# A change to a kernel

A Trainium2 kernel in raw Bass. Each change is traced through the code before it is run; then its result is given, and at the end why.

## The inputs

From the reference program:

~~~python
kernel_name = 'mk_cond_resid_d2_seqx_r2_08221c'
_drawn_inputs = setup_inputs
def setup_inputs(seed: int=0):
    np.random.seed(seed)
    _w = jnp.asarray
    def _rec_inputs():
        import jax
        import jax.numpy as jnp
        _rk = jax.random.key(seed)
        x = -0.0003929 + 0.9999 * jax.random.normal(jax.random.fold_in(_rk, 1), (4, 1024, 1024), jnp.float32)
        _lenS = 1024 - jax.random.randint(jax.random.fold_in(_rk, 7), (4,), 0, max(1, 1024 // 4) + 1, jnp.int32)
        _lenS2 = 1024 - jax.random.randint(jax.random.fold_in(_rk, 8), (4,), 0, max(1, 1024 // 4) + 1, jnp.int32)
        cond_2048 = 0.00782532 + 1.00527 * jax.random.normal(jax.random.fold_in(_rk, 11), (4, 1024), jnp.float32)
        return (x, cond_2048)
    x, cond_2048 = _rec_inputs()
    def _L0_cond_setup():
        import jax, jax.numpy as jnp
        import numpy as np
        HEADS = 16
        EPS = 1e-06
        def _rms_norm(x, g):
            xf = x.astype(jnp.float32)
            y = xf * jax.lax.rsqrt(jnp.mean(xf * xf, axis=-1, keepdims=True) + EPS)
            return y.astype(x.dtype) * g
        key = jax.random.key(seed)
        ks = jax.random.split(key, 6)
        b, n, dim, emb_dim = (4, 1024, 1024, 1024)
        d_head = dim // HEADS
        return {'x': jax.random.normal(ks[0], (b, n, dim), jnp.float32), 'emb': jax.random.normal(ks[1], (b, 1, emb_dim), jnp.float32), 'W_emb': jax.random.normal(ks[2], (emb_dim, 2 * dim), jnp.float32) * emb_dim ** (-0.5), 'b_emb': jnp.zeros((2 * dim,), jnp.float32), 'g_norm': jnp.ones((dim,), jnp.float32), 'W_qkv': jax.random.normal(ks[3], (dim, 3 * dim), jnp.float32) * dim ** (-0.5), 'g_q': jnp.ones((d_head,), jnp.float32), 'g_k': jnp.ones((d_head,), jnp.float32), 'W_out': jax.random.normal(ks[4], (dim, dim), jnp.float32) * dim ** (-0.5)}
    _L0_cond_all = _L0_cond_setup()
    _L0_cond_in = {k: v for k, v in _L0_cond_all.items() if k in ('W_emb', 'b_emb', 'g_norm', 'W_qkv', 'g_q', 'g_k', 'W_out')}
    del _L0_cond_all
    def _L1_cond_setup():
        import jax, jax.numpy as jnp
        import numpy as np
        key = jax.random.key(seed)
        k1, k2, k3 = jax.random.split(key, 3)
        B, L, D, K = (4, 2048, 1024, 4)
        x = jax.random.normal(k1, (B, L, D), dtype=jnp.float32)
        w = jax.random.normal(k2, (K, 1, D), dtype=jnp.float32) * 0.1
        b = jax.random.normal(k3, (D,), dtype=jnp.float32) * 0.1
        return {'x': x, 'w': w, 'b': b}
    _L1_cond_all = _L1_cond_setup()
    _L1_cond_in = {k: v for k, v in _L1_cond_all.items() if k in ('b',)}
    del _L1_cond_all
    return {'x': x, 'cond_2048': cond_2048, 'L0_cond_W_emb': _L0_cond_in['W_emb'], 'L0_cond_b_emb': _L0_cond_in['b_emb'], 'L0_cond_g_norm': _L0_cond_in['g_norm'], 'L0_cond_W_qkv': _L0_cond_in['W_qkv'], 'L0_cond_g_q': _L0_cond_in['g_q'], 'L0_cond_g_k': _L0_cond_in['g_k'], 'L0_cond_W_out': _L0_cond_in['W_out'], 'L1_cond_b': _L1_cond_in['b']}
def setup_inputs(seed=0):
    import zlib
    import numpy as np
    out = dict(_drawn_inputs(seed))
    spreads = {'L0_cond_b_emb': (0.0, 0.1),
     'L0_cond_g_norm': (1.0, 0.578),
     'L0_cond_g_q': (1.0, 0.6),
     'L0_cond_g_k': (1.0, 0.6)}
    factors = {}
    for name, (base, spread) in spreads.items():
        noise = np.random.default_rng([zlib.crc32(name.encode()), seed]).standard_normal(out[name].shape)
        drawn = base * np.exp(spread * noise) if base else spread * noise
        out[name] = jnp.asarray(drawn.astype(out[name].dtype))
    for name, factor in factors.items():
        out[name] = (out[name] * factor).astype(out[name].dtype)
    return out
~~~

## The kernel

This version passes the check below. Parts that the changes do not touch are left out, as marked.

~~~python
from contextlib import ExitStack
import numpy as np
import concourse.bass as bass
from concourse import mybir
P = 128
F32 = mybir.dt.float32
F16 = mybir.dt.float16
U32 = mybir.dt.uint32
I32 = mybir.dt.int32
ALU = mybir.AluOpType
ACT = mybir.ActivationFunctionType
AX = mybir.AxisListType
RMAX = bass.bass_isa.ReduceOp.max
EPS = 1e-6
DH = 64
# ... lines 16 to 19 left out
QK_UP = 64.0
# ... lines 21 to 23 left out
def need(eng, sem, count):
    if isinstance(count, int) and count <= 0:
        return
    eng.wait_ge(sem, count)
def dims(x, W_qkv):
    B, N, D = x.shape
    K = D // P
    assert N == D and K == 8 and B == 4 and W_qkv.shape == (D, 3 * D)
    return B, N, D, K
FRONT = 4
LATE = 24600
def late_chunk(late, c, K):
    size = K * 2 * 6 * DH
    return late[:, (c - FRONT) * size:(c - FRONT + 1) * size].rearrange("p (h s n) -> p h s n", h=K, s=2)
def bass_cond_attention_conv(nc, x, cond, W_emb, b_emb, g_norm, W_qkv, g_q, g_k, W_out, b_conv, out):
    B, N, D, K = dims(x, W_qkv)
    U = B * K
    with ExitStack() as ctx:
        def sb(name, shape, dt):
            return ctx.enter_context(nc.sbuf_tensor(name, shape, dt))
        def sem(name):
            return ctx.enter_context(nc.semaphore(name))
        const = dict(
            eye32=sb("eye32", [P, P], F32), eye16=sb("eye16", [P, P], F16),
            wo=sb("wo", [P, K, 2, D], F16),
            eps_u=sb("eps_u", [P, U], F32),
# ... lines 50 to 53 left out
            g_qk=sb("g_qk", [P, DH], F32),
            l_scale=sb("l_scale", [P, 1], F32),
            taps=sb("taps", [P, B, K], F32), conv_b=sb("conv_b", [P, K], F32),
            power=sb("power", [P, 4 * K], F32),
            mod_two=sb("mod_two", [P, B], F32),
        )
        shared = dict(
            w_sb=sb("w_sb", [P, K, 2, 6 * DH], F16),
            pT=sb("pT", [P, 8, 2 * K, P], F16),
            late=sb("late", [P, LATE], F16),
# ... lines 64 to 71 stand in the diff
        o_dram = nc.dram_tensor("o_dram", [B * (K // 2) * K, P, 4 * P], F16, kind="Internal").ap()
        mod_dram = nc.dram_tensor("mod_dram", [B, 2, K, P], F32, kind="Internal").ap()
        prepare(nc, const, shared, w_dram, x, cond, W_emb, b_emb, g_norm, W_qkv, g_q, g_k, b_conv)
        main(nc, const, shared, w_dram, mod_dram, xn_dram, o_dram, x, W_qkv, W_out, out)
def prepare(nc, const, shared, w_dram, x, cond, W_emb, b_emb, g_norm, W_qkv, g_q, g_k, b_conv):
# ... lines 77 to 83 stand in the diff
        def psum(name, shape, dt):
# ... lines 85 to 123 stand in the diff
        small_c = sem("small_c")
        emb_mm = sem("emb_mm")
# ... lines 126 to 128 left out
        wq_lo = sem("wq_lo")
        top_in = sem("top_in")
        top_all = sem("top_all")
        x_sq = sem("x_sq")
        x_ms = sem("x_ms")
        emb_v = W_emb.rearrange("(c p) n -> c p n", p=P)
        wq_v = W_qkv.rearrange("(c p) n -> c p n", p=P)
        x_t = x.rearrange("b n d -> (b n) d")
# ... lines 137 to 143 stand in the diff
            return wq_raw[:, c % 3, j * D:(j + 1) * D].rearrange("p (g h d) -> p g h d", h=2, d=DH)
        @block.sync
        def _(sp):
            def keep_wq(c):
# ... lines 148 to 179 stand in the diff
            nc.gpsimd.memset(const["power"][:], -0.5)
            nc.gpsimd.memset(const["carry"][:], 1.0).then_inc(eye, 1)
            pool.wait_ge(eye, 2)
            nc.gpsimd.affine_select(out=const["eye32"][:], in_=const["eye32"][:], compare_op=ALU.not_equal,
                                    fill=1.0, base=0, pattern=[[-1, P]], channel_multiplier=1).then_inc(eye, 1)
# ... lines 185 to 211 stand in the diff
        @block.tensor
        def _(pe):
            pe.wait_ge(small_in, 64)
            pe.wait_ge(eyed, 1)
            nc.tensor.transpose(ps_s[:, 0:rows], small[:], const["eye32"][0:rows, 0:rows]).then_inc(small_t, 1)
            pe.wait_ge(small_c, 1)
            cT = smallT[:, 0:B * K].rearrange("p (b c) -> p c b", c=K)
            nc.tensor.matmul(ps_t[:, 0:2 * K * B], const["eye32"][0:B, 0:P], const["eye32"][0:B, 8:8 + 2 * K * B],
                             start=True, stop=False)
            for c in range(K):
                pe.wait_ge(emb_in[c % 2], 16 * (c // 2 + 1))
                for m in range(2 * K):
                    last = nc.tensor.matmul(ps_t[:, m * B:(m + 1) * B], emb_w[:, c % 2, m * P:(m + 1) * P], cT[:, c, :],
# ... lines 225 to 238 stand in the diff
            def step(ins):
                steps[0] += 1
# ... lines 241 to 249 left out
            def scale_of(c):
                v.wait_ge(wq_in[c % 3], 16 * (c // 3 + 1))
                step(nc.vector.tensor_reduce(wq_max[:, c:c + 1], wq_raw[:, c % 3, :], axis=AX.X, op=ALU.max,
                                             apply_absolute_value=True))
                power_of_two(wq_two[:, c:c + 1], wq_max[:, c:c + 1])
# ... lines 255 to 270 stand in the diff
            v.wait_ge(eyed, 1)
            step(nc.vector.tensor_tensor(
                const["sel"][:].rearrange("p (h d) -> p h d", d=DH),
                const["eye32"][0:4, 0:2].rearrange("p (h a) -> p h a", a=1).to_broadcast([4, 2, DH]),
# ... lines 275 to 279 left out
            v.wait_ge(g_in, 32)
            step(nc.vector.tensor_tensor(const["g_qk"][:], gq[:, 0, :], gq[:, 1, :], ALU.mult))
            step(nc.vector.tensor_reduce(gmax[:, 0:1], const["g_qk"][:], axis=AX.X, op=ALU.max,
                                         apply_absolute_value=True))
            power_of_two(gmax[:, 1:2], gmax[:, 0:1])
            step(nc.vector.reciprocal(gmax[:, 2:3], gmax[:, 1:2]))
            step(nc.vector.tensor_scalar(const["g_qk"][:], const["g_qk"][:], gmax[:, 2:3], None, ALU.mult))
            step(nc.vector.tensor_scalar(const["l_scale"][:], gmax[:, 1:2], DH ** -0.5 / QK_UP ** 2, None, ALU.mult))
            for c in range(1, K):
# ... lines 289 to 296 stand in the diff
                smallT[:, row_embb:row_g].rearrange("p (m a) -> p m a", a=1).to_broadcast([P, 2 * K, B]), ALU.add))
            step(nc.vector.tensor_scalar(mod[:, 0], ssT[:, 0:K, :], 1.0, None, ALU.add))
            step(nc.vector.tensor_tensor(
                mod[:, 0], mod[:, 0],
                smallT[:, row_g:row_cb].rearrange("p (m a) -> p m a", a=1).to_broadcast([P, K, B]), ALU.mult))
            step(nc.vector.tensor_copy(mod[:, 1], ssT[:, K:2 * K, :]))
            for i in range(2):
                step(nc.vector.tensor_tensor(
                    mod[:, i], mod[:, i], wq_two[:].rearrange("p (m a) -> p m a", a=1).to_broadcast([P, K, B]),
                    ALU.mult))
            for b in range(B):
# ... lines 308 to 314 stand in the diff
            step(nc.vector.tensor_scalar(tmpb[:, 0], twoi[:, 0:B], X_UP, None, ALU.mult))
            for i in range(2):
                step(nc.vector.tensor_tensor(
# ... lines 318 to 323 stand in the diff
            step(nc.vector.tensor_scalar(tmpb[:, 2], tmpb[:, 2], EPS / down ** 2 / QK_UP ** 2, None, ALU.mult))
            step(nc.vector.tensor_copy(by_unit("eps_u"), column(tmpb[:, 2])))
            v.wait_ge(mod_t, 1)
            nc.vector.tensor_copy(shared["mod_rows"][:], ps_s[0:B * 2 * K, 0:P]).then_inc(mod_c, 1)
def main(nc, const, shared, w_dram, mod_dram, xn_dram, o_dram, x, W_qkv, W_out, out):
    B, N, D, K = dims(x, W_qkv)
# ... lines 330 to 332 left out
    KH = K // 2
# ... lines 334 to 337 left out
    INV_UP = 2.0 ** 22
    x_t = x.rearrange("b n d -> (b n) d")
# ... lines 340 to 346 stand in the diff
        def psum(name, shape, dt):
            return ctx.enter_context(nc.psum_tensor(name, shape, dt))
        def sem(name):
            return ctx.enter_context(nc.semaphore(name))
        xn_sb = sb("xn_sb", [P, K, 2 * K, P], F16)
        stage = sb("stage", [P, 2, 2 * KH, 3 * DH], F32)
        x_in = sb("x_in", [P, D], F32)
        qk_pair = sb("qk_pair", [P, 2, 2, KH, 2 * DH], F16)
# ... lines 355 to 370 left out
        ms = sb("ms", [P, 4 * KH], F32)
        rs = sb("rs", [P, 4 * KH], F32)
# ... lines 373 to 386 left out
        misc = psum("misc", [P, 512], F32)
# ... lines 388 to 396 left out
        wo_all = sem("wo_all")
        wo_scale = sem("wo_scale")
# ... lines 399 to 404 stand in the diff
        x_pw = sem("x_pw")
        x_mul = sem("x_mul")
# ... lines 407 to 412 left out
        qkv_ev = sem("qkv_ev")
        h_sq = sem("h_sq")
        h_ss = sem("h_ss")
        h_ms = sem("h_ms")
        h_pw = sem("h_pw")
        h_n = sem("h_n")
        h_hi = sem("h_hi")
        h_lo = sem("h_lo")
        v_hi = sem("v_hi")
        v_lo = sem("v_lo")
        h_tr = sem("h_tr")
        h_ev = sem("h_ev")
        k_ev = sem("k_ev")
# ... lines 426 to 488 left out
        first_x = [pT[:, i].rearrange("p c n -> p (c n)").bitcast(F32) for i in range(K)]
        first_pair = [p_pair[:, i] for i in range(4)]
        square = x_in
# ... lines 492 to 514 left out
        def _(sp):
# ... lines 516 to 523 left out
            def load_x(v):
                need(sp, x_lo, v)
                passed()
                sp.wait_ge(h_ss, 2 * (v - K) + 2)
                passed()
                sp.dma_start(x_in[:], x_t[bass.ds(v * P, P), :]).then_inc(x_ld, 16)
            def transpose_x(v, pair_, xT_, done):
                sp.wait_ge(x_lo, v + 1)
                passed()
                sp.dma_start_transpose(xT_, pair_.rearrange("p a n -> p (a n)")).then_inc(done, 16)
# ... lines 534 to 544 left out
                sp.wait_ge(x_st, 16 * (v - K))
                sp.sem_inc(x_st, 16)
# ... lines 547 to 554 stand in the diff
                             w_dram[bass.ds(w % K, 1), :, cs].rearrange("a p c s n -> (a p) (c s n)")
# ... lines 556 to 562 stand in the diff
                sp.wait_ge(x_st, 16 * ((b - 1) * K + t + 1))
                sp.dma_start(xn_sb[:, t].rearrange("p c n -> p (c n)"), xn_dram[(b - 1) * K + t]
# ... lines 565 to 575 left out
                sp.dma_start(o_dram[bass.ds((u // K) * (NG * K) + g * K + u % K, 1)].rearrange("a p n -> (a p) n"),
                             oT_pair[:].rearrange("p s n -> p (s n)")).then_inc(o_st, 16)
# ... lines 578 to 584 stand in the diff
                sp.dma_start(oT_in[:].rearrange("p c s n -> p c (s n)"),
                             o_dram[bass.ds(T * (K // 2), K)].rearrange("c p n -> p c n")).then_inc(oT_ld, 16)
            def x_block(T, par):
                return x_t[bass.ds((T - par) * P, QG), par * HN:(par + 1) * HN].rearrange("(a p) n -> p a n", p=P)
# ... lines 589 to 594 left out
            def store_out(T, par, hh):
                sp.wait_ge(f_ev, 2 * T + hh + 1)
                passed()
                cols = (4 * par + 2 * hh) * P
# ... lines 599 to 606 left out
            def load_last_xr(i):
# ... lines 608 to 614 left out
                elif i == 4:
                    sp.wait_ge(h_ss, 2 * U)
# ... lines 617 to 689 left out
                            load_xn(u // K + 1, t)
# ... lines 691 to 703 stand in the diff
            in_units(unit, sp, load_rows)
# ... lines 705 to 717 left out
        def _(pe):
            def score(u, p, par):
                need(pe, exp_done, slot(u, 2 * p))
                if p == 0:
                    pe.wait_ge(h_ev, 3 * u + 2)
                    pe.wait_ge(k_ev, u + 1)
# ... lines 724 to 764 left out
            def project(w, t, q0, q1, fins=None):
                if q0 == 0:
# ... lines 767 to 770 left out
                        pe.wait_ge(y_ev, 2 * fins + t + 1)
# ... lines 772 to 779 stand in the diff
                        last = nc.tensor.matmul(proj[:, t % 2, 0:6 * DH], xn_sb[:, t, i * K + c, :], w_sb[:, c, j, :],
# ... lines 781 to 783 left out
            def stacks(w, hf, j, bank, free):
                pe.wait_ge(h_hi, 2 * w + hf + 1)
                pe.wait_ge(h_lo, 2 * w + hf + 1)
# ... lines 787 to 792 left out
                last.then_inc(h_tr, 1)
# ... lines 794 to 836 left out
            def keep_clock(count):
                for _ in range(count):
                    nc.tensor.matmul(proj[:, 0, :], const["eye16"][:], const["eye16"][:, 0:1].to_broadcast([P, 512]),
                                     start=True, stop=True)
            def unit(u, par, qkv, xs, outs, fins):
# ... lines 842 to 844 left out
                for p in range(K):
                    if qkv and not outs and p == 7:
                        pe.wait_ge(qkv_ev, K * w + 7)
# ... lines 848 to 894 left out
                    if qkv and not outs and p == 5:
                        stacks(w, 0, 0, misc[:], (qkv_ev, 0))
                        stacks(w, 0, 1, proj[:, 1, :], (qkv_ev, K * w + 8))
            keep_clock(14)
            for t in range(K):
                project(0, t, 0, 4)
# ... lines 901 to 907 stand in the diff
            attend(U - 1, 2, 1, 1)
# ... lines 909 to 928 left out
        def _(act):
# ... lines 930 to 938 left out
            def high(u, p, h):
# ... lines 940 to 942 left out
                nc.scalar.activation(p_pair[:, s % 4, 0, :], prob[:, h, :], ACT.Copy).then_inc(hi_done, 1)
            def read_projection(w, t):
                hf = t // KH
                act.wait_ge(qkv_mm, K * w + t + 1)
                if t % KH == 0:
                    need(act, h_lo, 2 * (w - 1) + hf + 1)
                    need(act, v_lo, 2 * (w - 1) + hf + 1)
                nc.scalar.activation(stage[:, hf, 2 * (t % KH):2 * (t % KH) + 2, :],
                                     proj[:, t % 2, 0:6 * DH].rearrange("p (h n) -> p h n", h=2), ACT.Copy,
                                     scale=QKV_DOWN).then_inc(qkv_ev, 1)
            def squares(w, hf, free):
                act.wait_ge(qkv_ev, K * w + (hf + 1) * KH)
                need(act, h_ss, 2 * w + hf)
                need(act, *free)
                nc.scalar.activation(square[:].rearrange("p (t n) -> p t n", n=2 * DH),
                                     stage[:, hf, :, 0:2 * DH], ACT.Square).then_inc(h_sq, 1)
            def high_halves(w, hf):
                act.wait_ge(h_n, 2 * (2 * w + hf) + 2)
                need(act, h_tr, 4 * w + 2 * hf)
                for j in range(2):
                    last = nc.scalar.activation(
                        qk_pair[:, j, 0].rearrange("p t (h d) -> p (t h) d", d=DH),
                        stage[:, hf, :, j * DH:(j + 1) * DH], ACT.Copy)
                last.then_inc(h_hi, 1)
            def high_values(w, par, hf):
                act.wait_ge(qkv_ev, K * w + (hf + 1) * KH)
                need(act, pv_done, NG * (w - 1))
                nc.scalar.activation(v_pair[:, par, 2 * KH * hf:2 * KH * (hf + 1), 0:DH],
                                     stage[:, hf, :, 2 * DH:3 * DH], ACT.Copy).then_inc(v_hi, 1)
            def read_stacks(w, par, hf, j, count, bank, done=h_ev):
                act.wait_ge(h_tr, 4 * w + count + 1)
                nc.scalar.activation(stack[:, par, 2 * j:2 * j + 2, hf * HN:(hf + 1) * HN],
                                     bank.bitcast(F16).rearrange("p (a n) -> p a n", a=2),
                                     ACT.Copy).then_inc(done, 1)
            def x_square(v, i, ring, buffer, loaded, dump, free):
                act.wait_ge(*loaded)
                need(act, *free)
                need(act, x_ms, v - K - ring + 1)
                need(act, x_sq, v - K)
                nc.scalar.activation(dump, buffer, ACT.Square, accum_out=msx[:, i, 0:1]).then_inc(x_sq, 1)
# ... lines 983 to 1116 left out
                        scaled_eye(U - K)
            for v in range(K):
# ... lines 1119 to 1137 stand in the diff
            scales = U - K + 2
# ... lines 1139 to 1163 left out
        def _(pool):
            def half_power(w, hf):
                pool.wait_ge(h_ms, 2 * w + hf + 1)
                need(pool, h_n, 2 * (2 * w + hf))
                nc.gpsimd.tensor_tensor(rs[:], ms[:], const["power"][:, 0:4 * KH], ALU.pow).then_inc(h_pw, 1)
            def half_low(w, hf):
                pool.wait_ge(h_hi, 2 * w + hf + 1)
                for j in range(2):
                    last = nc.gpsimd.tensor_tensor(
                        qk_pair[:, j, 1].rearrange("p t (h d) -> p (t h) d", d=DH),
                        stage[:, hf, :, j * DH:(j + 1) * DH],
                        qk_pair[:, j, 0].rearrange("p t (h d) -> p (t h) d", d=DH), ALU.subtract)
                last.then_inc(h_lo, 1)
            def low_values(w, par, hf):
                pool.wait_ge(v_hi, 2 * w + hf + 1)
                vp = v_pair[:, par, 2 * KH * hf:2 * KH * (hf + 1), :]
                nc.gpsimd.tensor_tensor(vp[:, :, DH:2 * DH], stage[:, hf, :, 2 * DH:3 * DH], vp[:, :, 0:DH],
                                        ALU.subtract).then_inc(v_lo, 1)
            def x_power(v, i, ring):
                pool.wait_ge(x_ms, v - K + 1)
                need(pool, x_mul, v - ring + 1)
                nc.gpsimd.tensor_tensor(msx[:, i, 2:3], msx[:, i, 1:2], const["power"][:, 0:1],
                                        ALU.pow).then_inc(x_pw, 1)
            def x_low(v, buffer, pair_):
                pool.wait_ge(x_hi, v + 1)
                nc.gpsimd.tensor_tensor(pair_[:, 1], buffer, pair_[:, 0], ALU.subtract).then_inc(x_lo, 1)
            def o_lower(u, g):
                pool.wait_ge(o_hi, NG * u + g + 1)
                nc.gpsimd.tensor_tensor(o_half(u, g, 1), oT[:], o_half(u, g, 0), ALU.subtract).then_inc(o_low, 1)
            def unit(u, par, qkv, xs, outs, fins):
                w, v = u + 1, u + K
                begun = not (static(u) and u == 0)
                for p in range(K):
# ... lines 1197 to 1212 left out
                    if p == 6 and qkv:
                        half_low(w, 1)
                        low_values(w, 1 - par, 1)
                    if p == 7:
                        o_lower(u, 1)
# ... lines 1218 to 1227 stand in the diff
        @block.vector
        def _(dve):
            def maximum(u, p, h):
# ... lines 1231 to 1236 left out
                nc.vector.tensor_scalar(bias[:, s:s + 1], neg[:, s:s + 1], const["l_scale"][:, 0:1], P_SHIFT,
                                        ALU.mult, ALU.add).then_inc(bias_done, 1)
            def low(u, p, h):
                s = 2 * p + h
                dve.wait_ge(hi_done, slot(u, s) + 1)
                nc.vector.tensor_tensor(p_pair[:, s % 4, 1, :], prob[:, h, :], p_pair[:, s % 4, 0, :],
                                        ALU.subtract).then_inc(lo_done, 1)
            def read_keys(w, par):
                dve.wait_ge(h_tr, 4 * w + 3)
                nc.vector.tensor_copy(stack[:, par, 2:4, HN:2 * HN],
                                      misc[:].bitcast(F16).rearrange("p (a n) -> p a n", a=2)).then_inc(k_ev, 1)
            def sums(w, hf):
                n = 2 * w + hf
                dve.wait_ge(h_sq, n + 1)
                nc.vector.tensor_reduce(ms[:], square[:].rearrange("p (t d) -> p t d", d=DH), axis=AX.X,
                                        op=ALU.add).then_inc(h_ss, 1)
                dve.wait_ge(h_ss, n + 1)
                nc.vector.tensor_scalar(ms[:], ms[:], 1.0 / (DH * QK_UP ** 2), const["eps_u"][:, bass.ds(w, 1)],
                                        ALU.mult, ALU.add).then_inc(h_ms, 1)
            def normalise(w, hf):
                n = 2 * w + hf
                dve.wait_ge(h_pw, n + 1)
                qk_ = stage[:, hf, :, 0:2 * DH].rearrange("p t (j d) -> p t j d", d=DH)
                r_ = rs[:].rearrange("p (t j a) -> p t j a", j=2, a=1).to_broadcast([P, 2 * KH, 2, DH])
                nc.vector.tensor_tensor(qk_, qk_, r_, ALU.mult).then_inc(h_n, 1)
                dve.wait_ge(h_n, 2 * n + 1)
                q_ = stage[:, hf, :, 0:DH]
                g_ = const["g_qk"][:].rearrange("p (a d) -> p a d", a=1).to_broadcast([P, 2 * KH, DH])
                nc.vector.tensor_tensor(q_, q_, g_, ALU.mult).then_inc(h_n, 1)
            def x_mean(v, i, ring):
                dve.wait_ge(x_sq, v - K + 1)
                need(dve, x_pw, v - K - ring + 1)
                nc.vector.tensor_scalar(msx[:, i, 1:2], msx[:, i, 0:1], 1.0 / D, EPS, ALU.mult,
                                        ALU.add).then_inc(x_ms, 1)
            def x_multiply(v, i, buffer):
# ... lines 1272 to 1277 left out
                nc.vector.scalar_tensor_tensor(out=buffer, in0=buffer, scalar=rs_, in1=rows[:, 0],
                                               op0=ALU.mult, op1=ALU.mult).then_inc(x_mul, 1)
            def x_shift(v, buffer):
                dve.wait_ge(x_mul, v + 1)
                nc.vector.tensor_tensor(buffer, buffer, rows[:, 1], ALU.add).then_inc(x_mod, 1)
            def first_low(v):
                dve.wait_ge(x_hi, v + 1)
                nc.vector.tensor_tensor(first_pair[v % 4][:, 1], first_x[v], first_pair[v % 4][:, 0],
                                        ALU.subtract).then_inc(x_lo, 1)
            def wo_maximum(c):
                dve.wait_ge(wo_in[c // 2], 32)
                own = wo_raw[c][:, c * P:(c + 1) * P]
                nc.vector.tensor_tensor(own, own, const["eye32"][:], ALU.add).then_inc(wo_eye, 1)
# ... lines 1291 to 1293 left out
            def wo_maxima():
                dve.wait_ge(wo_mx, K)
                nc.vector.tensor_reduce(wo_top[:, 0:1], wo_max[:], axis=AX.X, op=ALU.max).then_inc(wo_rows, 1)
# ... lines 1297 to 1345 left out
            def convolve(T, par, hh, i):
# ... lines 1347 to 1357 left out
                nc.vector.tensor_scalar(y_[:, m, 0:H], ends[:, c, :], const["carry"][:, bass.ds(T, 1)], None,
                                        ALU.mult).then_inc(halo, 1)
                for k in range(TAPS - 1, -1, -1):
                    if k == TAPS - 1:
                        nc.vector.tensor_scalar(acc_[:, m, :], y_[:, m, k:k + QG], const["taps"][:, k, c:c + 1],
                                                const["conv_b"][:, c:c + 1], ALU.mult, ALU.add).then_inc(cv, 1)
# ... lines 1364 to 1366 left out
                    else:
                        dve.wait_ge(cv, 4 * n + TAPS - 1 - k)
                        nc.vector.scalar_tensor_tensor(out=acc_[:, m, :], in0=y_[:, m, k:k + QG],
                                                       scalar=const["taps"][:, k, c:c + 1], in1=acc_[:, m, :],
                                                       op0=ALU.mult, op1=ALU.add).then_inc(cv, 1)
# ... lines 1372 to 1432 left out
            for v in range(K):
                x_multiply(v, 0, first_x[v])
                if v:
# ... lines 1436 to 1444 stand in the diff
            for T in range(U - K - 1, U):
                for hh in range(2):
# ... lines 1447 to 1467 left out
~~~

## The check

Each version is built for the chip and then run in the instruction-level simulator with its race detector on. The run must end, and the outputs must be finite and agree with the reference within bounds. A version can fail by a data race, a semaphore race, a deadlock, NaN or inf, wrong values, a read of memory that it has not written, or a refusal by the build. The simulator fills memory that was never written with NaN and refuses most reads of bytes that still belong to an earlier tile.

## Change 1, to the kernel above

~~~diff
--- before.py
+++ after.py
@@ -64,8 +64,8 @@
             rows=sb("rows", [P, 2, D], F32),
             x_rs=sb("x_rs", [P, K], F32),
             mod_rows=sb("mod_rows", [B * 2 * K, P], F32),
-            w0_in=[sem(f"w0_in{c}") for c in range(K)],
-            late_out=[sem(f"late_out{c}") for c in range(FRONT, K)],
+            w0_in=sem("w0_in"), first_out=sem("first_out"),
+            late_out=[sem(f"late_out{i}") for i in range(2)],
         )
         w_dram = nc.dram_tensor("w_dram", [K, P, K, 2, 6 * DH], F16, kind="Internal").ap()
         xn_dram = nc.dram_tensor("xn_dram", [U - K, P, K * 2 * P], F16, kind="Internal").ap()
@@ -77,7 +77,7 @@
     B, N, D, K = dims(x, W_qkv)
     rows = B * K + 4 * K
     row_embb, row_g, row_cb = B * K, B * K + 2 * K, B * K + 3 * K
-    w0_in, late_out = shared["w0_in"], shared["late_out"]
+    w0_in, late_out, first_out = shared["w0_in"], shared["late_out"], shared["first_out"]
     with ExitStack() as ctx:
         def sb(name, shape, dt):
             return ctx.enter_context(nc.sbuf_tensor(name, shape, dt))
@@ -85,39 +85,40 @@
             return ctx.enter_context(nc.psum_tensor(name, shape, dt))
         def sem(name):
             return ctx.enter_context(nc.semaphore(name))
-        small = sb("small", [rows, P], F32)
-        smallT = sb("smallT", [P, rows], F32)
         emb_w = sb("emb_w", [P, 2, 2 * D], F32)
         wq_raw = sb("wq_raw", [P, 3, 3 * D], F32)
-        wq_pair = sb("wq_pair", [P, 2, K, 2, 6 * DH], F16)
-        dump = sb("dump", [P, D], F16)
-        ssT = sb("ssT", [P, 2 * K, B], F32)
-        mod = sb("mod", [P, 2, K, B], F32)
-        wide = sb("wide", [P, B, 2, K], F32)
-        gq = sb("gq", [P, 2, DH], F32)
-        wq_max = sb("wq_max", [P, K], F32)
-        wq_two = sb("wq_two", [P, K], F32)
+        wq_pair = sb("wq_pair", [P, 3, K, 2, 6 * DH], F16)
         wq_inv = sb("wq_inv", [P, K], F32)
         x_ss = sb("x_ss", [P, K], F32)
-        top = sb("top", [P, B], F32)
-        topr = sb("topr", [P, B], F32)
         twoi = sb("twoi", [P, B], F32)
-        gmax = sb("gmax", [P, 4], F32)
         tmpb = sb("tmpb", [P, 3, B], F32)
         ps_mod = psum("ps_mod", [P, 2 * D], F32)
         ps_t = psum("ps_t", [P, 512], F32)
         ps_s = psum("ps_s", [P, 512], F32)
         two = const["mod_two"]
+        dump = shared["rows"][:, 0].bitcast(F16)[:, 0:D]
+        spare = shared["rows"][:, 1]
+        small = spare[0:rows, 0:P]
+        smallT = spare[:, 128:128 + rows]
+        gq = spare[:, 256:384].rearrange("p (i d) -> p i d", i=2)
+        ssT = spare[:, 384:448].rearrange("p (m b) -> p m b", b=B)
+        mod = spare[:, 448:512].rearrange("p (i k b) -> p i k b", i=2, k=K)
+        wide = spare[:, 512:576].rearrange("p (b i k) -> p b i k", b=B, i=2)
+        wq_max = spare[:, 576:576 + K]
+        wq_two = spare[:, 592:592 + K]
+        top = spare[:, 608:608 + B]
+        topr = spare[:, 616:616 + B]
+        gmax = spare[:, 624:628]
         small_in = sem("small_in")
         g_in = sem("g_in")
         emb_in = [sem(f"emb_in{i}") for i in range(2)]
         wq_in = [sem(f"wq_in{i}") for i in range(3)]
-        x_in = [sem(f"x_in{c}") for c in range(K // 2)]
+        x_in = [sem(f"x_in{i}") for i in range(2)]
         mod_done = sem("mod_done")
         mod_t = sem("mod_t")
         mod_c = sem("mod_c")
         mod_bc = sem("mod_bc")
-        wq_out = [sem(f"wq_out{i}") for i in range(FRONT)]
+        wq_out = sem("wq_out")
         eye = sem("eye")
         eyed = sem("eyed")
         small_t = sem("small_t")
@@ -137,7 +138,7 @@
         first_x = [shared["pT"][:, i].rearrange("p c n -> p (c n)").bitcast(F32) for i in range(K)]
         block = ctx.enter_context(nc.Block())
         def pair_of(c):
-            return wq_pair[:, c % 2] if c < FRONT else late_chunk(shared["late"], c, K)
+            return wq_pair[:, c % 3] if c < FRONT else late_chunk(shared["late"], c, K)
         def by_head(c, s, j):
             return pair_of(c)[:, :, s, :].rearrange("p g (h j d) -> p g h j d", h=2, j=3)[:, :, :, j, :]
         def raw_by_head(c, j):
@@ -148,32 +149,42 @@
                 sp.wait_ge(wq_hi, 3 * (c + 1))
                 sp.wait_ge(wq_lo, c + 1)
                 sp.dma_start(shared["w_sb"][:, c].rearrange("p s n -> p (s n)"),
-                             pair_of(c)[:, 0].rearrange("p s n -> p (s n)")).then_inc(w0_in[c], 16)
+                             pair_of(c)[:, 0].rearrange("p s n -> p (s n)")
+                             ).then_inc(w0_in if c else first_out, 16)
                 sp.dma_start(w_dram[:, :, c].rearrange("h p s n -> p h (s n)"),
                              pair_of(c).rearrange("p h s n -> p h (s n)")
-                             ).then_inc(wq_out[c] if c < FRONT else late_out[c - FRONT], 16)
+                             ).then_inc((wq_out if c else first_out) if c < FRONT else late_out[0], 16)
             sp.dma_start(small[0:B * K, :], cond.rearrange("b (c p) -> (b c) p", p=P)).then_inc(small_in, 16)
             sp.dma_start(small[row_embb:row_g, :], b_emb.rearrange("(c p) -> c p", p=P)).then_inc(small_in, 16)
             sp.dma_start(small[row_g:row_cb, :], g_norm.rearrange("(c p) -> c p", p=P)).then_inc(small_in, 16)
             sp.dma_start(small[row_cb:rows, :], b_conv.rearrange("(c p) -> c p", p=P)).then_inc(small_in, 16)
-            for c in range(K):
+            def load_wq(c):
                 need(sp, wq_lo, c - 2)
                 sp.dma_start(wq_raw[:, c % 3, :], wq_v[c]).then_inc(wq_in[c % 3], 16)
-                if c == 0:
-                    sp.dma_start(gq[:, 0, :], g_q.rearrange("(a d) -> a d", a=1).to_broadcast([P, DH])
-                                 ).then_inc(g_in, 16)
-                    sp.dma_start(gq[:, 1, :], g_k.rearrange("(a d) -> a d", a=1).to_broadcast([P, DH])
-                                 ).then_inc(g_in, 16)
+            def load_emb(c):
                 need(sp, emb_mm, c - 1)
                 sp.dma_start(emb_w[:, c % 2, :], emb_v[c]).then_inc(emb_in[c % 2], 16)
-                if 2 <= c < 6:
-                    for v in (2 * c - 4, 2 * c - 3):
-                        sp.dma_start(first_x[v], x_t[v * P:(v + 1) * P, :]).then_inc(x_in[v // 2], 16)
-                if c >= 3:
-                    keep_wq(c - 3)
-            keep_wq(K - 3)
-            for c in range(FRONT):
-                sp.wait_ge(wq_out[c], 16)
+            load_wq(0)
+            sp.dma_start(gq[:, 0, :], g_q.rearrange("(a d) -> a d", a=1).to_broadcast([P, DH])).then_inc(g_in, 16)
+            sp.dma_start(gq[:, 1, :], g_k.rearrange("(a d) -> a d", a=1).to_broadcast([P, DH])).then_inc(g_in, 16)
+            load_wq(1)
+            load_emb(0)
+            load_wq(2)
+            load_emb(1)
+            load_emb(2)
+            for c in range(3, K):
+                load_wq(c)
+                if c == 3:
+                    keep_wq(0)
+                if c >= 4:
+                    for v in (2 * c - 8, 2 * c - 7):
+                        sp.dma_start(first_x[v], x_t[v * P:(v + 1) * P, :]).then_inc(x_in[v // 4], 16)
+                if c + 1 < K:
+                    load_emb(c + 1)
+            for c in range(1, K - 2):
+                keep_wq(c)
+            sp.wait_ge(first_out, 32)
+            sp.wait_ge(wq_out, 48)
         @block.gpsimd
         def _(pool):
             nc.gpsimd.memset(const["eye32"][:], 0.0).then_inc(eye, 1)
@@ -185,27 +196,26 @@
             nc.gpsimd.memset(const["carry"][:].rearrange("p (b k) -> p b k", k=K)[:, :, 0:2], 0.0).then_inc(eye, 1)
             pool.wait_ge(eye, 4)
             nc.gpsimd.tensor_copy(const["eye16"][:], const["eye32"][:]).then_inc(eyed, 1)
+            pool.wait_ge(top_in, 1)
+            nc.gpsimd.partition_all_reduce(topr[:], top[:], P, RMAX).then_inc(top_all, 1)
             pool.wait_ge(x_ms, 1)
             nc.gpsimd.tensor_tensor(shared["x_rs"][:], x_ss[:], const["power"][:, 0:K], ALU.pow)
-            pool.wait_ge(top_in, 1)
-            nc.gpsimd.partition_all_reduce(topr[:], top[:], P, RMAX).then_inc(top_all, 1)
         @block.scalar
         def _(act):
             def x_square(v):
-                act.wait_ge(x_in[v // 2], 32)
+                act.wait_ge(x_in[v // 4], 64)
                 need(act, x_sq, v)
                 nc.scalar.activation(dump[:], first_x[v], ACT.Square, accum_out=x_ss[:, v:v + 1]).then_inc(x_sq, 1)
             for c in range(K):
                 act.wait_ge(wq_scaled, c + 1)
-                if 2 <= c < FRONT:
-                    act.wait_ge(wq_out[c - 2], 16)
-                    act.wait_ge(w0_in[c - 2], 16)
+                if c == 3:
+                    act.wait_ge(first_out, 32)
                 for j in range(3):
                     nc.scalar.activation(by_head(c, 0, j), raw_by_head(c, j), ACT.Copy,
                                          scale=wq_inv[:, c:c + 1]).then_inc(wq_hi, 1)
-                if 3 <= c < 7:
-                    x_square(2 * c - 6)
-                    x_square(2 * c - 5)
+                if c >= K - 2:
+                    for v in range(4 * (c - K + 2), 4 * (c - K + 3)):
+                        x_square(v)
             for i in range(2):
                 act.wait_ge(mod_bc, i + 1)
                 nc.scalar.activation(shared["rows"][:, i], ps_mod[:, i * D:(i + 1) * D], ACT.Copy)
@@ -225,14 +235,14 @@
                                             start=False, stop=(c == K - 1 and m == 2 * K - 1))
                 last.then_inc(emb_mm, 1)
             pe.wait_ge(mod_done, 1)
+            nc.tensor.transpose(ps_s[0:B * 2 * K, 0:P], wide.rearrange("p b i k -> p (b i k)"),
+                                const["eye32"][:]).then_inc(mod_t, 1)
             for i in range(2):
                 for k in range(K):
                     last = nc.tensor.matmul(ps_mod[:, i * D + k * P:i * D + (k + 1) * P],
                                             wide[:, 0, i, k:k + 1].to_broadcast([P, P]), const["eye32"][:],
                                             start=True, stop=True)
                 last.then_inc(mod_bc, 1)
-            nc.tensor.transpose(ps_s[0:B * 2 * K, 0:P], wide[:].rearrange("p b i k -> p (b i k)"),
-                                const["eye32"][:]).then_inc(mod_t, 1)
         @block.vector
         def _(v):
             steps = [0]
@@ -255,16 +265,17 @@
                 step(nc.vector.reciprocal(wq_inv[:, c:c + 1], wq_two[:, c:c + 1]))
                 nc.vector.tensor_scalar(wq_inv[:, c:c + 1], wq_inv[:, c:c + 1], W_UP, None,
                                         ALU.mult).then_inc(wq_scaled, 1)
-            def lows_of(c):
+            def lows_of(c, parts=range(3)):
                 v.wait_ge(wq_scaled, c + 1)
-                for j in range(3):
+                for j in parts:
                     v.wait_ge(wq_hi, 3 * c + j + 1)
                     for h in range(2):
                         last = nc.vector.scalar_tensor_tensor(
                             out=by_head(c, 1, j)[:, :, h, :], in0=raw_by_head(c, j)[:, :, h, :],
                             scalar=wq_inv[:, c:c + 1], in1=by_head(c, 0, j)[:, :, h, :],
                             op0=ALU.mult, op1=ALU.subtract)
-                last.then_inc(wq_lo, 1)
+                if j == 2:
+                    last.then_inc(wq_lo, 1)
             v.wait_ge(small_t, 1)
             nc.vector.tensor_copy(smallT[:], ps_s[:, 0:rows]).then_inc(small_c, 1)
             v.wait_ge(small_c, 1)
@@ -289,8 +300,6 @@
                 scale_of(c)
                 if c < K - 1:
                     lows_of(c - 1)
-            v.wait_ge(x_sq, K)
-            nc.vector.tensor_scalar(x_ss[:], x_ss[:], 1.0 / D, EPS, ALU.mult, ALU.add).then_inc(x_ms, 1)
             v.wait_ge(emb_mm, K)
             step(nc.vector.tensor_tensor(
                 ssT[:], ps_t[:, 0:2 * K * B].rearrange("p (m b) -> p m b", b=B),
@@ -308,7 +317,7 @@
                 step(nc.vector.tensor_reduce(top[:, b:b + 1], mod[:, :, :, b], axis=AX.XY, op=ALU.max,
                                              apply_absolute_value=True))
             nc.vector.memset(gmax[:, 3:4], 0.0).then_inc(top_in, 1)
-            lows_of(K - 2)
+            lows_of(K - 2, range(1))
             v.wait_ge(top_all, 1)
             power_of_two(two[:], topr[:])
             step(nc.vector.reciprocal(twoi[:], two[:]))
@@ -318,6 +327,9 @@
                     wide[:, :, i, :].rearrange("p b k -> p k b"), mod[:, i],
                     tmpb[:, 0].rearrange("p (a b) -> p a b", a=1).to_broadcast([P, K, B]), ALU.mult))
             nc.vector.memset(gmax[:, 3:4], 1.0).then_inc(mod_done, 1)
+            lows_of(K - 2, range(1, 3))
+            v.wait_ge(x_sq, K)
+            nc.vector.tensor_scalar(x_ss[:], x_ss[:], 1.0 / D, EPS, ALU.mult, ALU.add).then_inc(x_ms, 1)
             lows_of(K - 1)
             down = 1.0 / (X_UP * W_UP * QKV_DOWN)
             step(nc.vector.tensor_tensor(tmpb[:, 2], twoi[:, 0:B], twoi[:, 0:B], ALU.mult))
@@ -340,7 +352,7 @@
     out_t = out.rearrange("b n d -> (b n) d")
     wo_v = W_out.rearrange("(c p) n -> c p n", p=P)
     w_sb, pT, rows, late = (shared[name] for name in ("w_sb", "pT", "rows", "late"))
-    w0_in, late_out = shared["w0_in"], shared["late_out"]
+    w0_in, late_out, first_out = shared["w0_in"], shared["late_out"], shared["first_out"]
     with ExitStack() as ctx:
         def sb(name, shape, dt):
             return ctx.enter_context(nc.sbuf_tensor(name, shape, dt))
@@ -399,6 +411,12 @@
         wo_hi = sem("wo_hi")
         wo_lo = sem("wo_lo")
         y_made = sem("y_made")
+        a_sq = sem("a_sq")
+        a_ss = sem("a_ss")
+        a_ms = sem("a_ms")
+        a_pw = sem("a_pw")
+        a_n = sem("a_n")
+        a_hi = sem("a_hi")
         x_ld = sem("x_ld")
         x_sq = sem("x_sq")
         x_ms = sem("x_ms")
@@ -547,8 +565,8 @@
             def load_w(w, i):
                 need(sp, qkv_mm, K * w)
                 if w == 1:
-                    for c in range(K - FRONT):
-                        sp.wait_ge(late_out[c], 16)
+                    for i_ in range(2):
+                        sp.wait_ge(late_out[i_], 32)
                 passed()
                 cs = slice(i * K // 4, (i + 1) * K // 4)
                 sp.dma_start(w_sb[:, cs].rearrange("p c s n -> p (c s n)"),
@@ -556,7 +574,7 @@
                              ).then_inc(w_in[i], 16)
             def load_wo(c):
                 if c == K - 1:
-                    sp.wait_ge(late_out[2], 16)
+                    sp.wait_ge(late_out[1], 32)
                 sp.dma_start(wo_raw[c], wo_v[c]).then_inc(wo_in[c // 2], 16)
             def load_xn(b, t):
                 sp.wait_ge(qkv_mm, K * (b * K - 1) + t + 1)
@@ -578,7 +596,7 @@
             def load_oT(T):
                 need(sp, op_mm, 2 * T)
                 if T == 0:
-                    sp.wait_ge(late_out[2], 16)
+                    sp.wait_ge(late_out[1], 32)
                 passed()
                 sp.wait_ge(o_st, 16 * (NG * (T + K - 1) + 2))
                 passed()
@@ -691,13 +709,13 @@
             sp.dma_start(mod_dram.rearrange("b i k p -> (b i k) p"), shared["mod_rows"][:]).then_inc(mod_out, 16)
             for c in range(K - 2, K):
                 sp.dma_start(w_sb[:, c].rearrange("p s n -> p (s n)"),
-                             late_chunk(late, c, K)[:, 0].rearrange("p s n -> p (s n)")).then_inc(w0_in[c], 16)
+                             late_chunk(late, c, K)[:, 0].rearrange("p s n -> p (s n)")).then_inc(w0_in, 16)
             for v in range(K):
                 transpose_x(v, first_pair[v % 4], xn_sb[:, v], xn_in[v])
             for c in range(K - 2, K):
                 sp.dma_start(w_dram[:, :, c].rearrange("h p s n -> p h (s n)"),
                              late_chunk(late, c, K).rearrange("p h s n -> p h (s n)")
-                             ).then_inc(late_out[c - FRONT], 16)
+                             ).then_inc(late_out[1], 16)
             for i in range(4):
                 load_w(1, i)
             load_x(K)
@@ -772,8 +790,11 @@
                     if static(w) and w % K == 0:
                         pe.wait_ge(xn_in[t], 16 * (w // K + 1))
                 for c in range(2 * q0, 2 * q1):
-                    if t == 0 and w == 0:
-                        pe.wait_ge(w0_in[c], 16)
+                    if t == 0 and w == 0 and c == 0:
+                        pe.wait_ge(first_out, 32)
+                        pe.wait_ge(w0_in, 16 * (K - 1))
+                    elif w == 0:
+                        pass
                     elif t == 0 and c % 2 == 0:
                         pe.wait_ge(w_in[c // 2], 16 * w)
                     for i, j in ((0, 0), (0, 1), (1, 0)):
@@ -901,7 +922,7 @@
             stacks(0, 0, 0, misc[:], (qkv_ev, 0))
             stacks(0, 0, 1, proj[:, 1, :], (qkv_ev, K))
             pe.wait_ge(qkv_ev, K - 1)
-            keep_clock(30)
+            keep_clock(14)
             stacks(0, 1, 1, misc[:], (h_ev, 1))
             stacks(0, 1, 0, proj[:, 0, :], (qkv_ev, K - 1))
             in_units(unit, pe)
@@ -1119,19 +1140,33 @@
                 x_high(v, first_x[v], first_pair[v % 4], (xn_in[v - 4], 16) if v >= 4 else (x_mod, 0))
                 if v >= 4:
                     read_projection(0, v - 4)
+            def head_squares(t0, t1, done):
+                act.wait_ge(qkv_ev, KH + t1)
+                act.wait_ge(h_ss, 1)
+                nc.scalar.activation(square[:].rearrange("p (t n) -> p t n", n=2 * DH)[:, 2 * t0:2 * t1],
+                                     stage[:, 1, 2 * t0:2 * t1, 0:2 * DH], ACT.Square).then_inc(done, 1)
+            def head_high(t0, t1, ready, count, done):
+                act.wait_ge(ready, count)
+                need(act, h_tr, 2)
+                for j in range(2):
+                    last = nc.scalar.activation(
+                        qk_pair[:, j, 0, t0:t1].rearrange("p t (h d) -> p (t h) d", d=DH),
+                        stage[:, 1, 2 * t0:2 * t1, j * DH:(j + 1) * DH], ACT.Copy)
+                last.then_inc(done, 1)
             squares(0, 0, (x_lo, 0))
-            for t in range(KH, K):
-                if t == K - 1:
-                    high_halves(0, 0)
-                    high_values(0, 0, 0)
-                read_projection(0, t)
-            squares(0, 1, (h_ss, 1))
-            for c in range(2):
-                act.wait_ge(late_out[c], 16)
+            read_projection(0, KH)
+            read_projection(0, KH + 1)
+            high_halves(0, 0)
+            read_projection(0, KH + 2)
+            head_squares(0, KH - 1, a_sq)
+            high_values(0, 0, 0)
+            read_projection(0, KH + 3)
+            head_squares(KH - 1, KH, h_sq)
+            act.wait_ge(late_out[0], 32)
             read_stacks(0, 0, 0, 0, 0, misc[:])
             read_stacks(0, 0, 0, 1, 1, proj[:, 1, :])
-            high_halves(0, 1)
-            read_stacks(0, 0, 1, 1, 2, misc[:], k_ev)
+            head_high(0, KH - 1, a_n, 2, a_hi)
+            head_high(KH - 1, KH, h_n, 4, h_hi)
             read_stacks(0, 0, 1, 0, 3, proj[:, 0, :])
             high_values(0, 0, 1)
             in_units(unit, act)
@@ -1218,10 +1253,17 @@
                     if u == 3 and p == 1:
                         pool.wait_ge(wo_rows, 1)
                         nc.gpsimd.partition_all_reduce(wo_top[:, 1:2], wo_top[:, 0:1], P, RMAX).then_inc(wo_all, 1)
-            for hf in range(2):
-                half_power(0, hf)
-                half_low(0, hf)
-                low_values(0, 0, hf)
+            half_power(0, 0)
+            half_low(0, 0)
+            pool.wait_ge(a_ms, 1)
+            need(pool, h_n, 2)
+            nc.gpsimd.tensor_tensor(rs[:, 0:4 * (KH - 1)], ms[:, 0:4 * (KH - 1)], const["power"][:, 0:4 * (KH - 1)],
+                                    ALU.pow).then_inc(a_pw, 1)
+            pool.wait_ge(h_ms, 2)
+            nc.gpsimd.tensor_tensor(rs[:, 4 * (KH - 1):], ms[:, 4 * (KH - 1):], const["power"][:, 0:4],
+                                    ALU.pow).then_inc(h_pw, 1)
+            low_values(0, 0, 0)
+            low_values(0, 0, 1)
             in_units(unit, pool)
             for g in range(2, 4):
                 o_lower(U - 1, g)
@@ -1436,9 +1478,41 @@
                     first_low(v - 1)
                 x_shift(v, first_x[v])
             first_low(K - 1)
-            for hf in range(2):
-                sums(0, hf)
-                normalise(0, hf)
+            def head_sums(t0, t1, ready, count, summed, done):
+                cols = slice(4 * t0, 4 * t1)
+                dve.wait_ge(ready, count)
+                nc.vector.tensor_reduce(ms[:, cols], square[:, 4 * t0 * DH:4 * t1 * DH].rearrange(
+                    "p (t d) -> p t d", d=DH), axis=AX.X, op=ALU.add).then_inc(summed[0], 1)
+                dve.wait_ge(*summed)
+                nc.vector.tensor_scalar(ms[:, cols], ms[:, cols], 1.0 / (DH * QK_UP ** 2), const["eps_u"][:, 0:1],
+                                        ALU.mult, ALU.add).then_inc(done, 1)
+            def head_normalise(t0, t1, ready, count, done, base):
+                dve.wait_ge(ready, count)
+                n = 2 * (t1 - t0)
+                qk_ = stage[:, 1, 2 * t0:2 * t1, 0:2 * DH].rearrange("p t (j d) -> p t j d", d=DH)
+                r_ = rs[:, 4 * t0:4 * t1].rearrange("p (t j a) -> p t j a", j=2, a=1).to_broadcast([P, n, 2, DH])
+                nc.vector.tensor_tensor(qk_, qk_, r_, ALU.mult).then_inc(done, 1)
+                dve.wait_ge(done, base + 1)
+                q_ = stage[:, 1, 2 * t0:2 * t1, 0:DH]
+                g_ = const["g_qk"][:].rearrange("p (a d) -> p a d", a=1).to_broadcast([P, n, DH])
+                nc.vector.tensor_tensor(q_, q_, g_, ALU.mult).then_inc(done, 1)
+            def head_low(t0, t1, ready, count):
+                dve.wait_ge(ready, count)
+                for j in range(2):
+                    last = nc.vector.tensor_tensor(
+                        qk_pair[:, j, 1, t0:t1].rearrange("p t (h d) -> p (t h) d", d=DH),
+                        stage[:, 1, 2 * t0:2 * t1, j * DH:(j + 1) * DH],
+                        qk_pair[:, j, 0, t0:t1].rearrange("p t (h d) -> p (t h) d", d=DH), ALU.subtract)
+                return last
+            sums(0, 0)
+            normalise(0, 0)
+            head_sums(0, KH - 1, a_sq, 1, (a_ss, 1), a_ms)
+            head_sums(KH - 1, KH, h_sq, 2, (h_ss, 2), h_ms)
+            head_normalise(0, KH - 1, a_pw, 1, a_n, 0)
+            head_normalise(KH - 1, KH, h_pw, 2, h_n, 2)
+            head_low(0, KH - 1, a_hi, 1)
+            head_low(KH - 1, KH, h_hi, 2).then_inc(h_lo, 1)
+            read_keys(0, 0)
             in_units(unit, dve)
             invert(U - 1, 3, 1)
             scale_values(U - 1, 2)
~~~

### Trace

1. Hunks in order.
 - Shared dict: eight `w0_in` semaphores become one plus `first_out`; four `late_out` become two.
 - Prepare buffers: `wq_pair` goes from 2 to 3 slots. `dump` moves into `rows[:,0]`. `small`, `smallT`, `gq`, `ssT`, `mod`, `wide`, `wq_max`, `wq_two`, `top`, `topr` and `gmax` move into `rows[:,1]`. `x_in` and `wq_out` are merged.
 - `pair_of` now uses `c % 3`.
 - Sync queue: a new order of `load_wq`, `load_emb`, x loads and `keep_wq`.
 - Pool and scalar: all-reduce before the pow; x squares moved to c = 6 and 7.
 - Tensor: the `wide` transpose moved ahead of the broadcasts.
 - Vector: `lows_of` split, `x_ms` later.
 - Main: count changes for `late_out`, `w0_in` and `first_out`; `keep_clock(14)`.
 - Head: the second half is split into 3 + 1 row tiles with `a_*` semaphores.

2. Do the merged counts add up? `first_out` gets two DMAs from `keep_wq(0)`, so 32. `wq_out` gets c = 1, 2, 3, so 48. `late_out[0]` gets c = 4, 5, so 32. `late_out[1]` gets c = 6, 7, so 32. `w0_in` gets c = 1..5 in prepare and 6, 7 in main: 7 × 16 = 112 = `16 * (K - 1)`. Each wait names the full total. The Trainium skill's DMA page warns that a partial count over DMAs in flight proves nothing about one of them; none of these waits is partial.

3. Is `wq_pair` slot 0 reused safely? Chunks 0, 1, 2 use slots 0, 1, 2, and chunk 3 returns to slot 0. Scalar runs `if c == 3: act.wait_ge(first_out, 32)`, which covers both reads of chunk 0. The low half of chunk 3 follows through `wq_hi`. Closed.

4. Do the views in `spare` overlap? Columns are 0:128 `small`, 128:192 `smallT`, 256:384 `gq`, 384:448 `ssT`, 448:512 `mod`, 512:576 `wide`, then 576:584, 592:600, 608:612, 616:620 and 624:628. They are disjoint.

5. Space. In bytes per partition: `wo` 32768, `w_sb` 12288, `pT` 32768, `late` 49200, `rows` 8192, `emb_w` 16384, `wq_raw` 36864, `wq_pair` 36864, together 225328. Printed small constants and leftovers are about 2208, giving 227536, against 229376 for 224 KiB. The old version had 213040 in the large buffers plus several KiB, already above 208 KiB, and it builds, so the smaller figure is not the bound here. Lines 50 to 53 hold further constants that are not printed, so the total stays open but is not shown to exceed.

6. Does the sync queue load every chunk of `W_emb`? The old loop called it for each c in 0..7. The new code calls `load_emb(0)`, `load_emb(1)`, `load_emb(2)`, then in `for c in range(3, K)` calls `load_emb(c + 1)` if `c + 1 < K`. With c = 3, 4, 5, 6 that gives chunks 4, 5, 6, 7, and c = 7 gives none. The set is 0, 1, 2, 4, 5, 6, 7. Chunk 3 has no load, and the sync block of prepare is printed whole here.

7. What does the missing load do to the semaphores? `emb_in[0]` is raised by chunks 0, 2, 4, 6 and `emb_in[1]` by 1, 5, 7. The tensor queue runs `pe.wait_ge(emb_in[c % 2], 16 * (c // 2 + 1))`:
 - c = 0 waits `emb_in[0]` >= 16: chunk 0 meets it, `emb_mm` = 1.
 - c = 1 waits `emb_in[1]` >= 16: chunk 1 meets it, `emb_mm` = 2.
 - c = 2 waits `emb_in[0]` >= 32: chunk 2, which needed `emb_mm` >= 1, meets it, `emb_mm` = 3.
 - c = 3 waits `emb_in[1]` >= 32: the second raise of this semaphore now comes from chunk 5.

8. Can chunk 5 be issued by then? `load_emb(4)` has `need(sp, emb_mm, 3)`, which is met. `load_emb(5)` has `need(sp, emb_mm, 4)`. The fourth increment comes from `last.then_inc(emb_mm, 1)`, inside the tensor c loop, at the end of trip 3. That trip cannot start its matmuls before `emb_in[1]` reaches 32. So sync holds at `emb_mm` >= 4 with the value 3, and tensor holds at `emb_in[1]` >= 32 with the value 16. No other queue raises either. This is a closed cycle on every schedule.

9. Does an earlier stall or fault come first? Before that point sync has `keep_wq(0)`, needing `wq_hi` 3 and `wq_lo` 1. Vector provides `wq_lo` after `scale_of(1)` and `lows_of(0)`, whose loads are issued. `load_wq(4)` needs `wq_lo` 2, from `lows_of(1)` after `scale_of(2)`, also loaded. Both are reachable, so the cycle in step 8 is the first stop.

10. Is `dump` against `rows[:,0]` exposed? The last Square writes `dump`, and the later `ACT.Copy` into `rows[:, 0]` waits on `mod_bc` only, while vector waits on `x_sq` after `mod_done`. So this same-engine overwrite has no completion wait between. It lies behind `mod_done`, which needs `emb_mm` = K, so it is never reached.

11. Head split in main: `a_n` reaches 2 before `head_high` of the first part. `h_n` goes 2, 3, 4, with waits at 2 + 1 and 4. `h_ss` reaches 2 and `h_ms` 2. The counts agree, and this too lies past the stop.

12. Weighing: the space total is tight but not shown to fail, and the overwrite in step 10 lies behind the stop. The missing chunk 3 load is certain and is met in prepare. The forecast is a deadlock between the sync and tensor queues over `emb_mm` and `emb_in[1]`.

Verdict before the run: it deadlocks (chance of passing: 2 in 100).

### Result

The version deadlocked.

~~~text
DeadlockException: Deadlock detected!
simulate(): machine quiescent with 57 timeline(s) still parked — deadlock:
  core 0 I-130: parked on SemWait { wait: SyncWait { sync_type: semaphore, id: 127, ant_name: Some("top_in"), wait_mode: sem_ge_imm, wait_value: Some(1), wait_reg: None }, receive_overhead_ns: 35 }
  core 0 I-157: parked on SemWait { wait: SyncWait { sync_type: semaphore, id: 124, ant_name: Some("wq_scaled"), wait_mode: sem_ge_imm, wait_value: Some(6), wait_reg: None }, receive_overhead_ns: 8 }
  core 0 I-254: parked on SemWait { wait: SyncWait { sync_type: semaphore, id: 107, ant_name: Some("emb_in1"), wait_mode: sem_ge_imm, wait_value: Some(32), wait_reg: None }, receive_overhead_ns: 29 }
[cut]
~~~

## Trying a fix

Steps 6 to 8 found it: `emb_in1` parked below 32 is the tensor queue's trip 3. Sync stops in `load_emb(5)`, before `load_wq(5)`, hence `wq_scaled` below 6 and `top_in` unmet. A repair must load chunk 3; step 10's overwrite, then reachable, needs `x_sq`.

~~~diff
--- before.py
+++ after.py
@@ -180,6 +180,5 @@
                     for v in (2 * c - 8, 2 * c - 7):
                         sp.dma_start(first_x[v], x_t[v * P:(v + 1) * P, :]).then_inc(x_in[v // 4], 16)
-                if c + 1 < K:
-                    load_emb(c + 1)
+                load_emb(c)
             for c in range(1, K - 2):
                 keep_wq(c)
@@ -217,4 +216,5 @@
                     for v in range(4 * (c - K + 2), 4 * (c - K + 3)):
                         x_square(v)
+            act.wait_ge(x_sq, K)
             for i in range(2):
                 act.wait_ge(mod_bc, i + 1)
~~~

The loop now loads chunks 3 to 7, so each `emb_in` semaphore gets four raises in chunk order, and `load_emb(c)` needs only chunk c - 2 consumed. The wait for `x_sq` at K orders the last write of `dump` before the copy into `rows[:, 0]`; its eight increments stand earlier on the same queue, so it adds no cycle. The space is unchanged. The main risk is a fault in the split head, whose printed counts agree. Chance of passing: 83 in 100.

The patched version passed the check.

The run confirms that loading chunk 3 ends the deadlock and that nothing behind the old stop fails the check; the patched version was not run on a chip. The patch cures the fault and keeps every other part of the change. Each load of chunks 4 to 7 now stands one trip later, so that much lookahead is given up. The `x_sq` wait orders the overwrite of step 10, but no run tested either hunk alone.

## Why change 1 failed

The deciding rule comes from the code: a wait needs an increment that can be issued without first passing that same wait. Before the change one loop called the `W_emb` load for every c in order, so each raise of `emb_in[c % 2]` came from the chunk that the tensor trip expected. A chip would be expected to hang too, because the semaphores hold the same values on every schedule (not run).

The trace in hindsight. The forecast was right, by the right cause: steps 6 to 8 decided it, and step 9 rightly found no earlier stop.

The open space total of step 5 is settled: both versions were built and reached the simulator.

Step 10 named a second weakness, a same-engine overwrite that the change made by moving `dump` into `rows`. The patched version closes it with `act.wait_ge(x_sq, K)`. Whether the check would have reported it alone was not run. The counts of the split head in step 11 agree with the pass.

To carry over. When a load loop is peeled or reordered, list the chunk indices it issues and count the raises of each alternating semaphore. Then check that the raise a consumer waits for does not itself need that consumer to have passed the same wait.
